# A change to a kernel

A Trainium2 kernel in raw Bass. Each change is traced through the code before it is run; then its result is given, and at the end why.

## The inputs

From the reference program:

~~~python
kernel_name = 'mk_perceiver_d4_seqx_r4_c9b012'
~~~

The reference program's inputs, by name, type and shape:

~~~text
x: float32 [32, 32, 256]
ctx_768: float32 [32, 257, 192]
L0_xattn_Wq: float32 [256, 256]
L0_xattn_bq: float32 [256]
L0_xattn_Wk: float32 [192, 256]
L0_xattn_bk: float32 [256]
L0_xattn_Wv: float32 [192, 256]
L0_xattn_bv: float32 [256]
L0_xattn_Wo: float32 [256, 256]
L0_xattn_bo: float32 [256]
L0_attn_Wq: float32 [256, 256]
L0_attn_Wk: float32 [256, 256]
L0_attn_Wv: float32 [256, 256]
L0_attn_Wo: float32 [256, 256]
L0_attn_Wqp: float32 [256, 256]
L0_attn_Wkp: float32 [256, 256]
L0_attn_lambda_raw: float32 [16]
L0_ffn_gate_w: float32 [256, 8]
L0_ffn_gate_b: float32 [8]
L0_ffn_w1: float32 [8, 256, 1024]
L0_ffn_b1: float32 [8, 1024]
L0_ffn_w2: float32 [8, 1024, 256]
L0_ffn_b2: float32 [8, 256]
L1_xattn_Wq: float32 [256, 256]
L1_xattn_bq: float32 [256]
L1_xattn_Wk: float32 [192, 256]
L1_xattn_bk: float32 [256]
L1_xattn_Wv: float32 [192, 256]
L1_xattn_bv: float32 [256]
L1_xattn_Wo: float32 [256, 256]
L1_xattn_bo: float32 [256]
L1_attn_w_qkv: float32 [256, 768]
L1_attn_w_out: float32 [256, 256]
L1_attn_b_out: float32 [256]
L1_attn_gamma: float32 [256]
L1_attn_beta: float32 [256]
L1_ffn_gate: float32 [256, 16]
L1_ffn_W1: float32 [16, 256, 512]
L1_ffn_b1: float32 [16, 512]
L1_ffn_W2: float32 [16, 512, 256]
L1_ffn_b2: float32 [16, 256]
L2_xattn_Wq: float32 [256, 512]
L2_xattn_Wk: float32 [192, 512]
L2_xattn_Wv: float32 [192, 512]
L2_xattn_Wo: float32 [512, 256]
L2_xattn_bo: float32 [256]
L2_attn_attention_mask: int32 [4, 512]
L2_attn_ln_attn_g: float32 [256]
L2_attn_ln_attn_b: float32 [256]
L2_attn_Wq: float32 [256, 256]
L2_attn_bq: float32 [256]
L2_attn_Wk: float32 [256, 256]
L2_attn_bk: float32 [256]
L2_attn_Wv: float32 [256, 256]
L2_attn_bv: float32 [256]
L2_attn_ln_conv_g: float32 [256]
L2_attn_ln_conv_b: float32 [256]
L2_attn_conv_w: float32 [256, 64, 4]
L2_attn_conv_b: float32 [256]
L2_attn_ln_boom_g: float32 [256]
L2_attn_ln_boom_b: float32 [256]
L2_attn_Wb: float32 [1024, 256]
L2_attn_bb: float32 [1024]
L2_attn_Wu: float32 [256, 1024]
L2_attn_bu: float32 [256]
L2_ffn_Wr: float32 [256, 8]
L2_ffn_br: float32 [8]
L2_ffn_W1: float32 [8, 256, 256]
L2_ffn_b1: float32 [8, 256]
L2_ffn_W2: float32 [8, 256, 256]
L2_ffn_b2: float32 [8, 256]
L3_xattn_Wq: float32 [256, 256]
L3_xattn_bq: float32 [256]
L3_xattn_Wk: float32 [192, 256]
L3_xattn_bk: float32 [256]
L3_xattn_Wv: float32 [192, 256]
L3_xattn_bv: float32 [256]
L3_attn_Wq: float32 [256, 16, 16]
L3_attn_Wk: float32 [256, 16, 16]
L3_attn_Wv: float32 [256, 16, 16]
L3_attn_Wout: float32 [16, 16, 256]
L3_ffn_qw: float32 [256, 256]
L3_ffn_qb: float32 [256]
L3_ffn_kw: float32 [256, 64]
L3_ffn_kb: float32 [64]
L3_ffn_vw: float32 [256, 64]
L3_ffn_vb: float32 [64]
L3_ffn_ow: float32 [256, 256]
L3_ffn_ob: float32 [256]
L3_ffn_gate_w: float32 [256, 8]
L3_ffn_w1: float32 [8, 256, 512]
L3_ffn_w2: float32 [8, 512, 256]
L3_ffn_norm1_w: float32 [256]
L3_ffn_norm2_w: float32 [256]
~~~

## The kernel

This version passes the check below. Parts that the changes do not touch are left out, as marked.

~~~python
from collections import namedtuple
from contextlib import ExitStack, contextmanager, nullcontext
import numpy as np
import concourse.bass as bass
from concourse import mybir
F32, F32R = mybir.dt.float32, mybir.dt.float32r
ALU = mybir.AluOpType
ACT = mybir.ActivationFunctionType
AX = mybir.AxisListType
ds = bass.ds
P = 128
B, S, D = 32, 32, 256
T = B * S
NT = T // P
BT = P // S
DC = D // P
LK, DK = 257, 192
LP = LK + LK % 2
BANK = 512
LN_EPS = 1e-5
RMS_EPS = 1e-6
NEG = -1.0e30
# ... lines 23 to 42 left out
    out["down8"] = np.tile(8 - np.arange(8), (P, 1)).astype(f)
    out["down16"] = np.tile(16 - np.arange(16), (P, 1)).astype(f)
    out["steps"] = np.tile((P * np.arange(NT)).astype(f), (P, 1))
    out["firsts"] = np.tile((P * np.arange(most_blocks(16, 3) + 1)).astype(f), (P, 1))
    out["spare"] = (np.arange(most_blocks(16, 3))[None, :] * P + p[:, None] + 1 - first_result()).astype(f)
    out["row"] = np.tile(np.arange(P).astype(f), (P, 1))
    out["targets"] = (1 + np.arange(3 * NT)[None, :] * P + p[:, None]).astype(f)
    out["eps"] = np.tile(np.array([LN_EPS, RMS_EPS, LN_EPS ** 2], f), (P, 1))
# ... lines 51 to 62 left out
    turned = np.zeros((B, 2 * P, LK), c.dtype)
    turned[:, 0:DK], turned[:, DK] = c.transpose(0, 2, 1), 1.0
    turned = turned.reshape(NT, BT, 2, P, LK).transpose(3, 0, 2, 1, 4)
# ... lines 66 to 129 left out
    def moe(gate, bias, b1, b2, tiled=True):
# ... lines 131 to 151 left out
def stage(k, names):
    k.stages += 1
    sems = {n: k.nc.alloc_semaphore(name=f"{n}_{k.stages}") for n in names.split()}
    clear_retired(k)
    with k.nc.Block() as block:
        yield block, namedtuple("Semaphores", sems)(**sems)
    k.retired = list(sems.values())
# ... lines 159 to 163 left out
def buffers(k, dtype=F32, **shapes):
    with ExitStack() as ctx:
        k.buffers += 1
        made = {n: ctx.enter_context(k.nc.sbuf_tensor(f"{n}_{k.buffers}", list(s), dtype)) for n, s in shapes.items()}
        yield namedtuple("Buffers", made)(**made)
def fetch_weights(k, sp):
    i = k.fetched
    if i < min(k.fetch_to, len(k.order)):
        k.fetched += 1
        name = k.order[i]
        width = held(k.fields[name])
        sp.dma_start(k.store[:, i % 2, 0:width], k.packed[name][:, 0:width]).then_inc(k.weights_loaded[i % 2], 16)
FIELDS = "wq wk wv wo bq bk bv bo wqp wkp lam gamma gamma2 beta conv cb g1 b1 g2 b2 g3 b3 gate gb"
FAR = ("ctx_turned", "ctx_rows", "ctx_tails")
# ... lines 178 to 182 left out
    views, at = {}, 0
# ... lines 184 to 194 left out
    return Weights(at=(k.weights_loaded[i % 2], 16 * (i // 2 + 1)), **views)
def place(k, name, wanted):
    at = 0
# ... lines 198 to 202 left out
def keep_awake(k, bank, n):
    for _ in range(n):
        k.nc.tensor.matmul(bank, k.ident, k.consts[:, 0:bank.shape[1]], start=True, stop=True)
def spread(ap, n, axis):
    shape = list(ap.shape)
    return ap.unsqueeze(axis).broadcast_to(shape[:axis] + [n] + shape[axis:])
# ... lines 209 to 213 left out
        def _(sp):
            for pair in range(NT // 2):
                sp.dma_start(k.x[:, 2 * pair:2 * pair + 2, :], k.in_x[:, 2 * pair:2 * pair + 2, :]).then_inc(x_loaded[pair], 16)
            sp.dma_start(k.consts[:], k.in_const).then_inc(s.consts_loaded, 16)
            fetch_weights(k, sp)
            sp.wait_ge(s.consts_loaded, 16)
        @block.scalar
        def _(act):
            act.wait_ge(s.consts_loaded, 16)
            nc.scalar.activation(k.warm[:], k.eps[:, 0:1], ACT.Sqrt)
        @block.vector
        def _(dve):
            for t in range(NT):
                dve.wait_ge(x_loaded[t // 2], 16)
                nc.vector.bn_stats(k.stats[:, t, :], k.x[:, t, :]).then_inc(s.noted, 1)
            for t in range(NT):
                dve.wait_ge(s.noted, t + 1)
                nc.vector.bn_aggr(k.mv[:, t, :], k.stats[:, t, :])
def load_early(k, sp, s, early, ahead=()):
# ... lines 233 to 251 left out
def prepare(k, src, z, ht=None, padded=None, jobs=(), token_major=(), gain=None, shift=None, w_at=None,
# ... lines 253 to 264 left out
    total = {e: owner.count(e) for e in ("act", "dve")}
    rank = [owner[:n].count(owner[n]) for n in range(len(units))]
    BANKS = 4
# ... lines 268 to 292 left out
        def _(sp):
            load_early(k, sp, s, early, ahead)
            if diagonal is not None:
                sp.wait_ge(s.diagonal_cleared, 2)
                for q in range(2):
                    sp.wait_ge(*taken(len(units) - 2 + q, 0))
                spread_values(k, sp, *diagonal, 0, s.values_kept)
# ... lines 300 to 553 left out
        def _(pe):
            for t in range(NT):
                for c in range(DC):
                    last = nc.tensor.transpose(k.ps[:, t // 2, (t % 2) * D + c * P:(t % 2) * D + (c + 1) * P],
                                               src[:, c, t * P:(t + 1) * P], k.ident)
                if t % 2:
                    last.then_inc(s.turned, 1)
        @block.scalar
        def _(act):
            nc.scalar.activation(k.warm[:], k.eps[:, 0:1], ACT.Sqrt)
        @block.vector
        def _(dve):
            def note(q):
                dve.wait_ge(s.added, q + 1)
                for t in range(2 * q, 2 * q + 2):
                    nc.vector.bn_stats(k.stats[:, t, :], dst[:, t, :]).then_inc(s.noted, 1)
            for q in range(NT // 2):
                dve.wait_ge(s.turned, q + 1)
                nc.vector.tensor_tensor(dst[:, 2 * q:2 * q + 2, :], adds[:, 2 * q:2 * q + 2, :],
                                        k.ps[:, q, :].rearrange("p (t d) -> p t d", d=D), ALU.add).then_inc(s.added, 1)
                if q:
                    note(q - 1)
            note(NT // 2 - 1)
            for t in range(NT):
                dve.wait_ge(s.noted, t + 1)
                nc.vector.bn_aggr(k.mv[:, t, :], k.stats[:, t, :])
def cross_attention(k, w, qt, given, clamp=None):
    nc = k.nc
    KB, VB, OB, SB, TB = 0, 2, 3, 4, 0
    TAIL, ONE = 2 * P, 16
# ... lines 584 to 887 left out
            def note(group):
                dve.wait_ge(s.y_added, group + 1)
                nc.vector.bn_stats(k.stats[:, group, :], k.x[:, group, :]).then_inc(s.noted, 1)
            def settle(group):
                dve.wait_ge(s.noted, group + 1)
                nc.vector.bn_aggr(k.mv[:, group, :], k.stats[:, group, :])
# ... lines 894 to 946 left out
def absorbed_attention(k, w, qt, given, rows):
# ... lines 948 to 950 left out
    SB, TB, CB, UB, QB, XB = 0, 2, 3, 4, 5, 7
# ... lines 952 to 962 left out
        def _(sp):
            with sp.Fori(0, B // 2 - 1) as it:
                for par in range(2):
                    n = 2 * it + par
                    sp.wait_ge(s.ctx_low, n + 1)
                    sp.wait_ge(s.ctx_split, n + 1)
                    sp.dma_start(given.c[:, par], k.ctx[ds(n + 2, 1)].rearrange("a p c l -> (a p) c l")).then_inc(ctx_loaded[par], 16)
                    sp.wait_ge(s.u_done, n + 1)
                    sp.dma_start(given.rows[:, par].unsqueeze(1), rows[:, ds(n + 2, 1)]).then_inc(rows_loaded[par], 16)
# ... lines 972 to 1202 left out
            def note(group):
                dve.wait_ge(s.y_added, group + 1)
                nc.vector.bn_stats(k.stats[:, ds(group, 1), :].rearrange("p a n -> p (a n)"),
                                   k.x[:, ds(group, 1), :].rearrange("p a d -> p (a d)")).then_inc(s.noted, 1)
            def settle(group):
                dve.wait_ge(s.noted, group + 1)
                nc.vector.bn_aggr(k.mv[:, group, :], k.stats[:, group, :])
# ... lines 1210 to 1252 left out
def self_attention(k, w, sets, kx, v, vx, into, causal=False, relu=False, scale=0.25, after=None):
    nc = k.nc
    SB, TB, PB, OB, YB = 0, 4, 5, 6, 7
    ONE = 16
# ... lines 1257 to 1268 left out
        return sum(len(spreads(engine, j)) for j in range(i + 1))
# ... lines 1270 to 1282 left out
        def _(sp):
            if len(sets) == 1:
                spread_values(k, sp, v, vx, 1, s.values_kept)
# ... lines 1286 to 1520 left out
def phase_features(k, w, qk, ph, amp, sn, cs, diagonal):
# ... lines 1522 to 1525 left out
    with stage(k, names) as (block, s), \
            buffers(k, f=[P, 2, DC, T], rms=[P, 2, 2, P], heads=[P, 4, 8, 16], eps=[P, 1], half=[P, 1], lam=[P, 2, DC]) as b:
        @block.gpsimd
        def _(pool):
            for g in range(4):
                rows = slice(g * 32, (g + 1) * 32)
                nc.gpsimd.tensor_copy(b.heads[rows].rearrange("p q h d -> p (q h) d"),
                                      spread(k.ident[rows, rows], 16, 2)).then_inc(s.heads_set, 1)
            pool.wait_ge(s.heads_set, 4)
            clear_diagonal(k, *diagonal, s.diagonal_cleared)
        @block.sync
        def _(sp):
            for half, kept in enumerate((s.kept0, s.kept1)):
                sp.wait_ge(s.diagonal_cleared, half + 2)
                spread_values(k, sp, *diagonal, half, kept)
# ... lines 1541 to 1628 left out
        def _(pe):
            def sums(u):
# ... lines 1631 to 1654 left out
def gate(k, w, n_exp, top, kind, comb, comb_t):
    nc = k.nc
    E = n_exp
    CAP = int(1.25 * T * top / E)
    W = NT * E
    down = k.down8 if E == 8 else k.down16
    mm_name = "step exp_done mask_ready spread_done comb_ready turned"
    with stage(k, mm_name) as (block, s), \
# ... lines 1663 to 1665 left out
        def _(pe):
            if kind in ("sequence", "capacity"):
                pe.wait_ge(s.mask_ready, 1)
                flat = b.mask[:].rearrange("p t e -> p (t e)")
# ... lines 1670 to 1683 left out
        def _(act):
            if kind != "sequence":
                act.wait_ge(s.step, EXP_AT[kind])
                nc.scalar.activation(b.pr[:], b.pr[:], ACT.Exp,
                                     scale=-1.0 if kind == "capacity" else 1.0).then_inc(s.exp_done, 1)
            if comb_t is not None:
                act.wait_ge(s.turned, 1)
                nc.scalar.copy(comb_t[:].rearrange("e (a n) -> e a n", a=2), k.ps[0:E, 2:4, :])
        @block.vector
        def _(dve):
            steps = [0]
            def step(ins):
                steps[0] += 1
                ins.then_inc(s.step, 1)
                dve.wait_ge(s.step, steps[0])
            def over_experts(a):
                return spread(a[:], E, 2)
            dve.wait_ge(*w.at)
            logits = k.ps[:, 6, 0:W].rearrange("p (t e) -> p t e", e=E)
# ... lines 1703 to 1746 left out
            if kind == "capacity":
                step(nc.vector.tensor_tensor(b.pr[:], b.pr[:], over_experts(b.rs), ALU.mult))
                dve.wait_ge(s.spread_done, 1)
                ranks = k.ps[:, 1, 0:W].rearrange("p (t e) -> p t e", e=E)
# ... lines 1751 to 1755 left out
def ffn(k, w, n_exp, hid, w1, w2, func, comb, comb_t, into, b1=None, row_bias=None, also=None, raw=None):
    nc = k.nc
    HC = hid // P
    RING = 4
# ... lines 1760 to 1764 left out
    with stage(k, names) as (block, s), \
# ... lines 1766 to 1772 left out
        def slot(j, h):
# ... lines 1774 to 1791 left out
        def _(pe):
            def hidden(it, j, h):
                if h == 0 and j % 2 == 0:
                    pe.wait_ge(s.w1_split, 2 * it + j // 2 + 1)
                pe.wait_ge(s.g_ready, chunk(it, j, h) + 1)
                for t, (p1, p2) in enumerate(TERMS):
                    for c in range(DC):
                        mm = nc.tensor.matmul(k.ps[:, slot(j, h), :], r.w1[:, j // 2, p1, c, h * P:(h + 1) * P],
                                              r.x[:, p2, c, (j % 2) * 512:(j % 2 + 1) * 512],
                                              start=t == 0 and c == 0, stop=t == 2 and c == DC - 1)
                mm.then_inc(s.h_done, 1)
            def outputs(it, j, h):
# ... lines 1804 to 1895 left out
        def _(dve):
# ... lines 1897 to 1931 left out
            def note(it, j):
                for t in range(4):
                    tile = j % 2 * 4 + t
                    dve.wait_ge(s.y_free, 4 * (4 * it + j) + t + 1 + 4)
                    nc.vector.bn_stats(k.stats[:, tile, :], into[:, tile, :]).then_inc(s.noted, 1)
                for t in range(4):
                    tile = j % 2 * 4 + t
                    dve.wait_ge(s.noted, tile + 1)
                    nc.vector.bn_aggr(k.mv[:, tile, :], k.stats[:, tile, :])
# ... lines 1941 to 1958 left out
def mixture(k, w, n_exp, hid, top, kind, w1, w2, func, b1, into, finish=None):
    nc = k.nc
    E, HC = n_exp, hid // P
    CAP = int(1.25 * T * top / E)
    W = NT * E
    NB = most_blocks(E, top)
    NC = NB + NB % 2
    down = k.down8 if E == 8 else k.down16
    XB, HB, YB, IB = 0, 2, 6, 2
# ... lines 1968 to 1970 left out
    with stage(k, names) as (block, s), \
            buffers(k, l=[P, NT, E], r=[P, NT, E], eq=[P, NT, E], pick=[P, top, NT, E], pr=[P, NT, E],
                    own=[P, top, NT, E], m=[P, NT], m1=[P, NT], sm=[P, NT], rs=[P, NT], total=[P, E], over=[P, E, NT],
                    count=[P, E], end=[P, E], slot=[P, NT, E], valid=[P, NT, E], held=[P, top, NT], lost=[P, top, NT],
# ... lines 1975 to 1982 left out
        w1_loaded, w2_loaded = [s.w1_loaded0, s.w1_loaded1], [s.w2_loaded0, s.w2_loaded1]
# ... lines 1984 to 1986 left out
        def hidden_bank(par, h):
            return k.ps[:, HB + (h % 4 if HC >= 4 else 2 * par + h), 0:P]
# ... lines 1989 to 2028 left out
        def _(pe):
# ... lines 2030 to 2036 left out
            spare = k.ps[:, HB + 3, 0:D]
# ... lines 2038 to 2040 left out
            flat = r_.mask[:].rearrange("p t e -> p (t e)")
# ... lines 2042 to 2059 left out
            def hidden(n, par, turns, first):
# ... lines 2061 to 2069 left out
            def outputs(n, par, turns, first):
                pe.wait_ge(w2_loaded[par], 16 * (turns + 1))
                if not first:
                    pe.wait_ge(s.y_ready, n - 1)
                for h in range(HC):
                    pe.wait_ge(s.g_ready, n * HC + h + 1)
                    mm = nc.tensor.matmul(k.ps[:, YB + par, 0:D], b.g[:, par, h, :], b.w2[:, par, h, :],
                                          start=h == 0, stop=h == HC - 1)
                mm.then_inc(s.y_done, 1)
# ... lines 2079 to 2084 left out
            def biases():
                for t in range(NT):
                    bank = k.ps[:, HB + t // 2, t % 2 * D:(t % 2 + 1) * D]
# ... lines 2088 to 2107 left out
        def _(act):
            def body(n, par, turns):
                if b1 is not None:
                    act.wait_ge(b1_loaded[par], 16 * (turns + 1))
                for h in range(HC):
                    act.wait_ge(s.h_done, n * HC + h + 1)
                    if b1 is not None:
                        nc.scalar.activation(b.g[:, par, h, :], hidden_bank(par, h), func,
                                             bias=b.b1[:, par, h:h + 1]).then_inc(s.g_ready, 1)
                    else:
                        nc.scalar.activation(b.g[:, par, h, :], hidden_bank(par, h), func).then_inc(s.g_ready, 1)
            nc.scalar.copy(r_.ones[:], k.ones)
            nc.scalar.copy(r_.before[:], k.before).then_inc(s.rounded, 1)
# ... lines 2121 to 2130 left out
            act.wait_ge(sent[0], 16 * ((NB + 1) // 2))
            act.wait_ge(sent[1], 16 * (NB // 2))
            for t in range(1, NT, 2):
                act.dma_start(b.back[:, t], result_rows(t)).then_inc(returned[t], 16)
            if finish is not None:
                for t in range(NT):
                    act.wait_ge(s.summed, (t // 2 * 2) * top + 2 * top - 1 + t % 2)
# ... lines 2138 to 2141 left out
                    if t % 4 == 3:
                        act.wait_ge(s.squared, t + 1)
                        nc.scalar.activation(fin.root[:, t - 3:t + 1], fin.mean[:, t - 3:t + 1], ACT.Sqrt,
                                             bias=k.eps[:, 1:2]).then_inc(s.rooted, 1)
        @block.gpsimd
        def _(pool):
            def gather(n):
                nc.gpsimd.indirect_dma_start(b.x[:, n % 4, :], None, k.rows,
                                             bass.IndirectOffsetOnAxis(ap=u.token[:, n:n + 1], axis=0)).then_inc(x_loaded[n % 4], 16)
# ... lines 2151 to 2164 left out
        def _(dve):
            steps = [0]
            def step(ins):
                steps[0] += 1
                ins.then_inc(s.step, 1)
                dve.wait_ge(s.step, steps[0])
            def over_experts(a):
                return spread(a[:], E, 2)
# ... lines 2173 to 2175 left out
            logits = k.ps[:, 6, 0:W].rearrange("p (t e) -> p t e", e=E)
# ... lines 2177 to 2183 left out
            left, best = f.l, f.m1
            for n in range(top):
# ... lines 2186 to 2194 left out
                if n < top - 1:
                    step(nc.vector.scalar_tensor_tensor(f.r[:], f.pick[:, n], NEG, left[:], ALU.mult, ALU.add))
                    left = f.r
            dve.sem_inc(s.mask_ready, 1)
            dve.wait_ge(s.ranks_done, 1)
            ranks = k.ps[:, 1, 0:W].rearrange("p (t e) -> p t e", e=E)
            by_tile = k.ps[:, 7, 0:W].rearrange("p (t e) -> p e t", e=E)
# ... lines 2202 to 2227 left out
            for n in range(top):
                nc.vector.tensor_tensor(r_.hot[:, n], spread(k.row, NT, 1), spread(f.lo[:, n], P, 2),
                                        ALU.is_equal).then_inc(s.hot_ready, 1)
# ... lines 2231 to 2234 left out
            dve.sem_inc(s.experts_ready, 1)
# ... lines 2236 to 2265 left out
            def body(n, par, turns, first=False, last=False):
# ... lines 2267 to 2270 left out
                dve.wait_ge(s.y_done, n + 1)
                nc.vector.tensor_copy(b.y[:, par, :], k.ps[:, YB + par, 0:D]).then_inc(s.y_ready, 1)
            if b1 is not None:
                dve.wait_ge(s.comb_turned, 1)
                mask = k.tile8 if E == 8 else k.head8[:, 24:32]
# ... lines 2276 to 2285 left out
            for pair in range(0, NT, 2):
                if b1 is not None:
                    dve.wait_ge(s.bias_done, pair + 2)
                for n in range(top):
                    for t in (pair, pair + 1):
                        if n == 0:
                            dve.wait_ge(returned[t], 16)
                        else:
                            dve.wait_ge(s.summed, pair * top + 2 * n - 1 + t - pair)
                        sofar = into[:, t, :]
                        if n == 0 and b1 is not None:
                            sofar = k.ps[:, HB + t // 2, t % 2 * D:(t % 2 + 1) * D]
                        nc.vector.scalar_tensor_tensor(into[:, t, :], b.back[:, t, n, :], f.share[:, n, t:t + 1], sofar,
                                                       ALU.mult, ALU.add).then_inc(s.summed, 1)
                if finish is None:
                    for t in (pair, pair + 1):
                        dve.wait_ge(s.summed, pair * top + 2 * top - 1 + t - pair)
                        nc.vector.bn_stats(k.stats[:, t, :], into[:, t, :]).then_inc(s.noted, 1)
            if finish is None:
                for t in range(NT):
                    dve.wait_ge(s.noted, t + 1)
                    nc.vector.bn_aggr(k.mv[:, t, :], k.stats[:, t, :])
            if finish is not None:
                def scale(t):
                    if t % 4 == 0:
                        dve.wait_ge(s.rooted, t // 4 + 1)
                        nc.vector.reciprocal(fin.inverse[:, t:t + 4], fin.root[:, t:t + 4]).then_inc(s.inverted, 1)
                        dve.wait_ge(s.inverted, t // 4 + 1)
                    nc.vector.scalar_tensor_tensor(into[:, t, :], into[:, t, :], fin.inverse[:, t:t + 1], finish,
                                                   ALU.mult, ALU.mult).then_inc(s.scaled, 1)
                dve.wait_ge(s.summed, NT * top)
                scale(0)
                for t in range(NT):
                    if t + 1 < NT:
# ... lines 2320 to 2325 stand in the diff
    with stage(k, "conv_done") as (block, s):
        @block.tensor
        def _(pe):
            pe.wait_ge(*w.at)
            for m in range(DC):
                for half in range(2):
                    for j in range(taps):
                        mm = nc.tensor.matmul(k.ps[:, 2 * m + half, :], w.conv[:, m, j, :],
                                              hp[:, m, half * 16:(half + 1) * 16, j:j + S], start=j == 0, stop=j == taps - 1)
                    mm.then_inc(s.conv_done, 1)
        @block.scalar
        def _(act):
            for t in range(NT):
                nc.scalar.activation(once[:, t, :], twice[:, t, :], ACT.Copy, scale=k.std2[:, t:t + 1])
            for q in (0, 2):
                act.wait_ge(s.conv_done, q + 1)
                nc.scalar.activation(ct[:, q // 2, 0:512], k.ps[:, q, :], ACT.Identity, bias=w.cb[:, q // 2:q // 2 + 1])
        @block.vector
        def _(dve):
            for q in (1, 3):
                dve.wait_ge(s.conv_done, q + 1)
                nc.vector.tensor_scalar(ct[:, q // 2, 512:1024], k.ps[:, q, :], w.cb[:, q // 2:q // 2 + 1], None, ALU.add)
def pool_keys(k, q, key, v, into):
    nc = k.nc
    PAIRS = NT // 2
    with stage(k, "queries_averaged keys_ready keys_averaged values_ready added noted") as (block, s), \
# ... lines 2352 to 2365 left out
        def _(act):
            nc.scalar.activation(k.warm[:], k.eps[:, 0:1], ACT.Sqrt)
        @block.vector
        def _(dve):
# ... lines 2370 to 2373 left out
            def add(pair):
                dve.wait_ge(s.values_ready, pair + 1)
                tiles = into[:, 2 * pair:2 * pair + 2, :]
                nc.vector.tensor_tensor(tiles, tiles, b.values[:, 2 * pair:2 * pair + 2, :], ALU.add).then_inc(s.added, 1)
            def note(pair):
                dve.wait_ge(s.added, pair + 1)
                for t in range(2 * pair, 2 * pair + 2):
                    nc.vector.bn_stats(k.stats[:, t, :], into[:, t, :]).then_inc(s.noted, 1)
# ... lines 2382 to 2394 left out
            for t in range(NT):
                dve.wait_ge(s.noted, t + 1)
                nc.vector.bn_aggr(k.mv[:, t, :], k.stats[:, t, :])
def wide_cross_attention(k, w, ht, given, turned, rows):
    nc = k.nc
    SB, PB, UB, XB, OB, QB = 0, 1, 2, 3, 4, 5
    SLOTS, REST = 3, DK + 1 - P
    names = ("loaded0 loaded1 loaded2 cleared padded q_done q_ready scores_done max_ready probs_ready tail_spread "
             "rsum_ready turned pt_ready u_done u_ready u_turned ut_ready o_done added noted")
    with stage(k, names) as (block, s), \
# ... lines 2405 to 2408 left out
        def _(sp):
            for i in range(NT - SLOTS):
                slot = i % SLOTS
                sp.wait_ge(s.u_done, i + 1)
                sp.dma_start(given.c0[:, slot], turned[:, i + SLOTS, 0]).then_inc(loaded[slot], 16)
                sp.dma_start(given.c1[:, slot], turned[0:REST, i + SLOTS, 1]).then_inc(loaded[slot], 16)
                sp.dma_start(given.rows[:, slot], rows[:, i + SLOTS]).then_inc(loaded[slot], 16)
        @block.gpsimd
        def _(pool):
            nc.gpsimd.memset(b.pb[:], 0.0).then_inc(s.cleared, 1)
            nc.gpsimd.memset(b.u[:, DK + 1:2 * P], 0.0).then_inc(s.padded, 1)
            nc.gpsimd.memset(b.u[:, DK:DK + 1], 1.0).then_inc(s.padded, 1)
        @block.tensor
        def _(pe):
# ... lines 2423 to 2430 left out
            def scores(i):
                slot = i % SLOTS
                if i >= SLOTS:
                    pe.wait_ge(loaded[slot], 48 * (i // SLOTS))
# ... lines 2435 to 2442 left out
            def turn_probs(i):
# ... lines 2444 to 2446 left out
                nc.tensor.transpose(k.ps[:, PB, 2 * P:3 * P], b.pb[:], k.ident).then_inc(s.turned, 1)
            def weighted_context(i):
                slot = i % SLOTS
# ... lines 2450 to 2463 left out
            def outputs(i):
                pe.wait_ge(s.ut_ready, i + 1)
                for c in range(2):
                    mm = nc.tensor.matmul(k.ps[:, OB, 0:D], b.ut[:, c, :], w.wv[:, c, :], start=c == 0, stop=c == 1)
                mm.then_inc(s.o_done, 1)
# ... lines 2469 to 2483 left out
        def _(act):
            def take_queries(i):
                act.wait_ge(s.q_done, i + 1)
                nc.scalar.activation(b.q0[:, i % 2, :], k.ps[:, QB + i % 2, 0:P], ACT.Identity, bias=given.bqk[:, 0:1])
                nc.scalar.activation(b.q1[:, i % 2, :], k.ps[0:REST, QB + i % 2, P:2 * P], ACT.Identity,
                                     bias=given.bqk[0:REST, 1:2]).then_inc(s.q_ready, 1)
            def exponentials(i):
                act.wait_ge(s.max_ready, i + 1)
                nc.scalar.activation(b.p[:], k.ps[:, SB, 0:LK], ACT.Exp, bias=b.nmax[:, 0:1],
                                     accum_out=b.sums[:, i % 2:i % 2 + 1]).then_inc(s.probs_ready, 1)
# ... lines 2494 to 2510 left out
        def _(dve):
            def maxima(i):
                dve.wait_ge(s.scores_done, i + 1)
                nc.vector.tensor_reduce(b.nmax[:], k.ps[:, SB, 0:LK], AX.X, ALU.max, negate=True).then_inc(s.max_ready, 1)
            def spread_tails(i):
                dve.wait_ge(s.probs_ready, i + 1)
                nc.vector.tensor_scalar(b.pb[:, 0:BT], k.seq4, b.p[:, 2 * P:LK], None, ALU.mult).then_inc(s.tail_spread, 1)
                nc.vector.reciprocal(b.rsum[:, i % 2:i % 2 + 1], b.sums[:, i % 2:i % 2 + 1]).then_inc(s.rsum_ready, 1)
            def take_turned(i):
                dve.wait_ge(s.turned, i + 1)
# ... lines 2521 to 2524 left out
            def add(i):
                dve.wait_ge(s.o_done, i + 1)
                nc.vector.tensor_tensor(k.x[:, i, :], k.x[:, i, :], k.ps[:, OB, 0:D], ALU.add).then_inc(s.added, 1)
            def note(i):
                dve.wait_ge(s.added, i + 1)
                nc.vector.bn_stats(k.stats[:, i, :], k.x[:, i, :]).then_inc(s.noted, 1)
            def settle(i):
                dve.wait_ge(s.noted, i + 1)
                nc.vector.bn_aggr(k.mv[:, i, :], k.stats[:, i, :])
            maxima(0)
            dve.wait_ge(s.cleared, 1)
# ... lines 2536 to 2551 left out
def build(nc, args, packed, fields, order):
    k = Core()
    k.nc, k.stages, k.buffers, k.retired = nc, 0, 0, []
# ... lines 2555 to 2559 left out
    with ExitStack() as ctx:
        def sb(name, *shape):
            return ctx.enter_context(nc.sbuf_tensor(f"{name}_sb", list(shape), F32))
        k.x = sb("x", P, NT, D)
        k.z = sb("z", P, NT, D)
        k.ht = sb("ht", P, DC, T)
        k.store = sb("store", P, 2, max(held(fields[name]) for name in order))
        k.consts = sb("consts", P, int(k.in_const.shape[1]))
        k.stats, k.mv, k.warm = sb("stats", P, NT, 6), sb("mv", P, NT, 2), sb("warm", P, 1)
        k.std2 = sb("std2", P, NT)
        made, at = constants(), 0
# ... lines 2571 to 2573 left out
        k.ident, k.head8, k.seq4, k.causal, k.first = (
            made[n] for n in ("ident", "head8", "seq4", "causal", "first"))
        k.before, k.ones, k.down8, k.down16, k.mean = (made[n] for n in ("before", "ones", "down8", "down16", "mean"))
        k.eps = made["eps"]
# ... lines 2578 to 2580 left out
        k.steps, k.firsts, k.spare = (made[n] for n in ("steps", "firsts", "spare"))
        k.row, k.targets, k.dump = made["row"], made["targets"], first_result()
        k.rows = nc.dram_tensor("rows", (T, D), F32).ap()
        k.values = nc.dram_tensor("values", (T, 16 * 17), F32).ap()
        k.results = nc.dram_tensor("results", (k.dump + 3 * T, D), F32).ap()
        k.ps = ctx.enter_context(nc.psum_tensor("ps", [P, 8, BANK], F32))
# ... lines 2587 to 2597 left out
        for name in order:
# ... lines 2599 to 2610 left out
            if name in ("L0_xattn", "L1_xattn"):
                with buffers(k, qt=[P, DC, T], c=[P, 3, 2, LP], t0=[P, B], t1=[DK - P, B], vt=[P, NT, 16, 17]) as b:
                    prepare(k, k.x, k.z, jobs=[(b.qt, w.wq, w.bq, 0.25)], w_at=w.at,
                            early=[(b.t0[:], k.ctx_t0), (b.t1[:], k.ctx_t1)] + [(b.c[:, n], k.ctx[n]) for n in range(3)],
                            clear_early=[b.vt[:]], known=True)
                    cross_attention(k, w, b.qt, b, clamp=1.0e4 if name == "L1_xattn" else None)
            if name in ("L1_attn", "L3_attn", "L3_gqa"):
                with buffers(k, qt=[P, DC, T], kt=[P, DC, T], v=[P, NT, 16, 17], vx=[P, NT, BT, 4, 4, 17],
                             kx=[P, 2, 1, DC, 4, P]) as b:
                    prepare(k, k.x, k.z, jobs=[(b.qt, w.wq, w.bq, 1.0), (b.kt, w.wk, w.bk, 1.0)],
                            token_major=[(b.v, w.wv, w.bv)], w_at=w.at, known=True, diagonal=(b.v, b.vx))
                    self_attention(k, w, [(b.qt, b.kt)], b.kx, b.v, b.vx, k.x if name == "L3_attn" else k.z,
                                   causal=name == "L3_attn", relu=name == "L1_attn",
                                   after={"L1_attn": "added", "L3_gqa": "turned"}.get(name))
            if name == "L0_attn":
                with buffers(k, qk=[P, 2, DC, T], v=[P, NT, 16, 17], vx=[P, NT, BT, 4, 4, 17], far=[P, 4, DC, T]) as b:
                    ph, amp = b.far[:, 0:2], b.far[:, 2:4]
                    prepare(k, k.x, k.z, jobs=[(b.qk[:, 0], w.wq, None, 1.0), (b.qk[:, 1], w.wk, None, 1.0),
                                               (ph[:, 0], w.wqp, None, 1.0), (ph[:, 1], w.wkp, None, 1.0)],
                            token_major=[(b.v, w.wv, None)], w_at=w.at, known=True)
                    with buffers(k, sn=[P, 2, DC, T], cs=[P, 2, DC, T]) as f:
                        phase_features(k, w, b.qk, ph, amp, f.sn, f.cs, (b.v, b.vx))
                        kx = b.far[:].rearrange("p u c t -> p (u c t)")[:, 0:2 * 3 * DC * 4 * P].rearrange(
                            "p (s m c h t) -> p s m c h t", s=2, m=3, c=DC, h=4)
                        self_attention(k, w, [(t[:, 0], t[:, 1]) for t in (b.qk, f.sn, f.cs)], kx, b.v, b.vx, k.x, causal=True)
            if name in ("L0_ffn", "L1_ffn", "L2_ffn", "L3_ffn"):
                n_exp, hid, top, kind, func = {
                    "L0_ffn": (8, 1024, 2, "softmax", ACT.Gelu), "L1_ffn": (16, 512, 3, "masked", ACT.Relu),
                    "L2_ffn": (8, 256, 2, "sequence", ACT.Gelu), "L3_ffn": (8, 512, 2, "capacity", ACT.Gelu)}[name]
                biased = name != "L3_ffn"
                w1, w2 = args[f"{name}_w1"], args[f"{name}_w2"]
                if name in SPARSE:
                    if biased:
                        prepare(k, k.x, k.z, ht=k.ht, known=True, w_at=w.at, logits=w.gate)
                    b1 = place(k, name, "b1") if biased else None
# ... lines 2646 to 2657 stand in the diff
                turned, rows, tails = (place(k, name, field) for field in FAR)
                turned = turned.rearrange("p (i c j l) -> p i c j l", i=NT, c=2, j=BT)
                rows = rows.rearrange("p (i j h d) -> p i j h d", i=NT, j=BT, h=2)
                with buffers(k, qk=[P, DC, DK + 1], bqk=[P, DC], c0=[P, 3, BT, LK], c1=[DK + 1 - P, 3, BT, LK],
                             rows=[P, 3, BT, 2, DK], tails=[P, NT, DK]) as b:
                    given = []
                    for n in range(3):
                        given += [(b.c0[:, n], turned[:, n, 0], k.context_ahead[n]),
                                  (b.c1[:, n], turned[0:DK + 1 - P, n, 1], k.context_ahead[n]),
                                  (b.rows[:, n], rows[:, n], k.context_ahead[n])]
                    given.insert(3, (b.tails[:].rearrange("p i d -> p (i d)"), tails, k.context_ahead[0]))
                    prepare(k, k.x, k.z, ht=k.ht, w_at=w.at, fold=(w.wq, w.wk, w.bq, b.qk[:], b.bqk, 1.0 / 16),
                            ahead=given, known=True)
                    wide_cross_attention(k, w, k.ht, b, turned, rows)
            if name == "L2_attn":
                pad = w.conv.shape[2] - 1
                with buffers(k, hn=[P, NT, D]) as b:
                    with buffers(k, hp=[P, DC, B, S + pad], ct=[P, DC, T]) as f:
                        prepare(k, k.x, b.hn, padded=f.hp[:, :, :, pad:], gain=w.g1, shift=w.b1, w_at=w.at, known=True, once=True,
# ... lines 2677 to 2679 left out
                    with buffers(k, raw1=[P, DC, 1024], raw2=[P, 1024 // P, D]) as raw:
                        w1, w2 = args["L2_boom_w1"], args["L2_boom_w2"]
                        with buffers(k, q=[P, NT, 16, 17], key=[P, NT, 16, 17], v=[P, NT, 16, 17]) as f:
# ... lines 2683 to 2692 left out
def kernel(**inputs):
# ... lines 2694 to 2715 left out
    args = {n: nc.dram_tensor(f"in_{n}", a.shape, mybir.dt.from_np(a.dtype), kind="ExternalInput").ap()
            for n, a in arrays.items()}
    args["out_0"] = nc.dram_tensor("out_0", (P, NT, D), F32, kind="ExternalOutput").ap()
# ... lines 2719 to 2721 left out
~~~

## The check

Each version is built for the chip and then run in the instruction-level simulator with its race detector on. The run must end, and the outputs must be finite and agree with the reference within bounds. A version can fail by a data race, a semaphore race, a deadlock, NaN or inf, wrong values, a read of memory that it has not written, or a refusal by the build. The simulator fills memory that was never written with NaN and refuses most reads of bytes that still belong to an earlier tile.

## Change 1, to the kernel above

~~~diff
--- before.py
+++ after.py
@@ -2320,6 +2320,233 @@
                         scale(t + 1)
                     dve.wait_ge(s.scaled, t + 1)
                     nc.vector.tensor_tensor(k.x[:, t, :], k.x[:, t, :], into[:, t, :], ALU.add).then_inc(s.finished, 1)
+def by_sequence(k, w, n_exp, hid, w1, w2, func, htx, into):
+    nc = k.nc
+    E, HC, TOP, RING = n_exp, hid // P, 2, 4
+    W = NT * E
+    NB = (B * TOP + E * (BT - 1)) // BT
+    HB, YB = 2, 6
+    OUT = (2, 3, 4, 5)
+    names = ("step rounded mask_ready ranks_done experts_ready places_ready seqs_done seqs_ready bias_ready turned turned_ready "
+             "cleared scaled w1_loaded0 w1_loaded1 w1_loaded2 w1_loaded3 w2_loaded0 w2_loaded1 w2_loaded2 w2_loaded3 "
+             "x_pool x_act h_done g_ready y_done added summed y_added noted")
+    with stage(k, names) as (block, s), \
+            buffers(k, l=[P, NT, E], r=[P, NT, E], eq=[P, NT, E], pick=[P, TOP, NT, E], m=[P, NT], first=[P, 1],
+                    total=[P, E], over=[P, E, NT], count=[P, E], end=[P, E], past=[P, NB, E], of=[P, NB], slot=[P, NT, E],
+                    own=[P, TOP, NT, E], at=[P, TOP, NT], places=[P, NB * BT], is_expert=[P, NB, E],
+                    terms=[P, NB, HC, E], bias=[P, NB, HC], turned=[E, T]) as f, \
+            buffers(k, F32R, mask=[P, NT, E], hot=[P, TOP, NT, NB * BT], ids=[P, NT, 2], ones=[P, P], before=[P, P]) as r_, \
+            buffers(k, mybir.dt.int32, expert=[P, NB], seq=[1, NB * BT]) as u, \
+            buffers(k, w1=[P, RING, DC, hid], w2=[P, RING, HC, D], x=[P, 2, DC, P], g=[P, 2, HC, P], sums=[P, DC, S + T]) as b:
+        w1_loaded = [s.w1_loaded0, s.w1_loaded1, s.w1_loaded2, s.w1_loaded3]
+        w2_loaded = [s.w2_loaded0, s.w2_loaded1, s.w2_loaded2, s.w2_loaded3]
+        def hidden_bank(n, h):
+            return k.ps[:, HB + n % 2 * HC + h, 0:P]
+        def positions(engine, n):
+            return nc.values_load_multi_w_load_instructions(u.seq[0:1, n * BT:(n + 1) * BT], engines=(engine,),
+                                                            min_val=0, max_val=B)[1]
+        @block.sync
+        def _(sp):
+            sp.wait_ge(s.experts_ready, 1)
+            for n in range(NB):
+                e = sp.value_load(u.expert[0:1, n:n + 1], min_val=0, max_val=E - 1)
+                if n >= RING:
+                    sp.wait_ge(s.h_done, (n - RING + 1) * HC)
+                sp.dma_start(b.w1[:, n % RING], w1[ds(e, 1)].rearrange("a p c n -> (a p) c n")).then_inc(w1_loaded[n % RING], 16)
+                if n >= RING:
+                    sp.wait_ge(s.y_done, n - RING + 1)
+                sp.dma_start(b.w2[:, n % RING], w2[ds(e, 1)].rearrange("a p h d -> (a p) h d")).then_inc(w2_loaded[n % RING], 16)
+                if n == RING - 1:
+                    fetch_weights(k, sp)
+        @block.tensor
+        def _(pe):
+            def hidden(n):
+                pe.wait_ge(w1_loaded[n % RING], 16 * (n // RING + 1))
+                pe.wait_ge(s.x_pool, 2 * (n + 1))
+                pe.wait_ge(s.x_act, 2 * (n + 1))
+                if n >= 2:
+                    pe.wait_ge(s.g_ready, HC * (n - 1))
+                for h in range(HC):
+                    for c in range(DC):
+                        mm = nc.tensor.matmul(hidden_bank(n, h), b.w1[:, n % RING, c, h * P:(h + 1) * P], b.x[:, n % 2, c, :],
+                                              start=c == 0, stop=c == DC - 1)
+                    mm.then_inc(s.h_done, 1)
+            def outputs(n):
+                pe.wait_ge(w2_loaded[n % RING], 16 * (n // RING + 1))
+                if n >= 2:
+                    pe.wait_ge(s.added, BT * (n - 1))
+                for c in range(DC):
+                    for h in range(HC):
+                        if c == 0:
+                            pe.wait_ge(s.g_ready, HC * n + h + 1)
+                        mm = nc.tensor.matmul(k.ps[:, YB + n % 2, c * P:(c + 1) * P], b.w2[:, n % RING, h, c * P:(c + 1) * P],
+                                              b.g[:, n % 2, h, :], start=h == 0, stop=h == HC - 1)
+                mm.then_inc(s.y_done, 1)
+            spare = k.ps[:, HB + 3, 0:D]
+            keep_awake(k, spare, 6)
+            pe.wait_ge(s.rounded, 3)
+            pe.wait_ge(s.mask_ready, 1)
+            flat = r_.mask[:].rearrange("p t e -> p (t e)")
+            nc.tensor.matmul(k.ps[:, 1, 0:W], r_.ones[:], flat, start=True, stop=True)
+            nc.tensor.matmul(k.ps[:, 0, 0:W], r_.before[:], flat, start=True, stop=False)
+            for t in range(NT - 1):
+                mm = nc.tensor.matmul(k.ps[:, 0, (t + 1) * E:W], r_.ones[:], spread(r_.mask[:, t, :], NT - 1 - t, 1),
+                                      start=False, stop=t == NT - 2)
+            mm.then_inc(s.ranks_done, 1)
+            for t in range(NT):
+                for n in range(TOP):
+                    mm = nc.tensor.matmul(k.ps[0:E, HB + t // 4, t % 4 * P:(t % 4 + 1) * P], f.pick[:, n, t, :], k.first,
+                                          start=n == 0, stop=n == TOP - 1)
+            mm.then_inc(s.turned, 1)
+            keep_awake(k, spare, 6)
+            for n in range(TOP):
+                pe.wait_ge(s.places_ready, n + 1)
+                for t in range(NT):
+                    mm = nc.tensor.matmul(k.ps[0:2, YB + 1, 0:NB * BT], r_.ids[:, t, :], r_.hot[:, n, t, :],
+                                          start=n == 0 and t == 0, stop=n == TOP - 1 and t == NT - 1)
+            mm.then_inc(s.seqs_done, 1)
+            keep_awake(k, spare, 4)
+            pe.wait_ge(s.turned_ready, 1)
+            pe.wait_ge(s.seqs_ready, 1)
+            hidden(0)
+            for n in range(NB):
+                if n + 1 < NB:
+                    hidden(n + 1)
+                outputs(n)
+            for t in range(NT):
+                bank = k.ps[:, OUT[t // 2], t % 2 * D:(t % 2 + 1) * D]
+                if t == 0:
+                    pe.wait_ge(s.g_ready, HC * NB)
+                if t == 0:
+                    pe.wait_ge(s.added, BT * NB)
+                for c in range(DC):
+                    nc.tensor.matmul(bank[:, c * P:(c + 1) * P], f.turned[:, t * P:(t + 1) * P], w.b2[0:E, c * P:(c + 1) * P],
+                                     start=True, stop=False)
+                    mm = nc.tensor.matmul(bank[:, c * P:(c + 1) * P], b.sums[:, c, S + t * P:S + (t + 1) * P], k.ident,
+                                          start=False, stop=True)
+                mm.then_inc(s.summed, 1)
+        @block.scalar
+        def _(act):
+            def gather(n):
+                seqs = positions(mybir.EngineType.Activation, n)
+                if n >= 2:
+                    act.wait_ge(s.h_done, HC * (n - 1))
+                for j in range(2, BT):
+                    nc.scalar.copy(b.x[:, n % 2, :, j * S:(j + 1) * S], htx[:, :, ds(seqs[j] * S, S)]).then_inc(s.x_act, 1)
+            act.wait_ge(s.turned, 1)
+            nc.scalar.copy(f.turned[:].rearrange("e (a n) -> e a n", a=2), k.ps[0:E, HB:HB + 2, :]).then_inc(s.turned_ready, 1)
+            nc.scalar.activation(k.warm[:], k.eps[:, 0:1], func)
+            act.wait_ge(s.cleared, 1)
+            act.wait_ge(s.seqs_ready, 1)
+            gather(0)
+            gather(1)
+            act.wait_ge(s.bias_ready, 1)
+            for n in range(NB):
+                if n >= 2:
+                    act.wait_ge(s.y_done, n - 1)
+                for h in range(HC):
+                    act.wait_ge(s.h_done, HC * n + h + 1)
+                    nc.scalar.activation(b.g[:, n % 2, h, :], hidden_bank(n, h), func,
+                                         bias=f.bias[:, n, h:h + 1]).then_inc(s.g_ready, 1)
+                if n + 2 < NB:
+                    gather(n + 2)
+            nc.scalar.activation(k.warm[:], k.eps[:, 0:1], ACT.Sqrt)
+        @block.gpsimd
+        def _(pool):
+            nc.gpsimd.memset(htx[:, :, 0:S], 0.0).then_inc(s.cleared, 1)
+            nc.gpsimd.memset(b.sums[:].rearrange("p c t -> p (c t)"), 0.0).then_inc(s.cleared, 1)
+            pool.wait_ge(s.cleared, 2)
+            pool.wait_ge(s.seqs_ready, 1)
+            for n in range(NB):
+                seqs = positions(mybir.EngineType.Pool, n)
+                if n >= 2:
+                    pool.wait_ge(s.h_done, HC * (n - 1))
+                for j in range(2):
+                    nc.gpsimd.tensor_copy(b.x[:, n % 2, :, j * S:(j + 1) * S], htx[:, :, ds(seqs[j] * S, S)]).then_inc(s.x_pool, 1)
+        @block.vector
+        def _(dve):
+            steps = [0]
+            def step(ins):
+                steps[0] += 1
+                ins.then_inc(s.step, 1)
+                dve.wait_ge(s.step, steps[0])
+            def over_experts(a):
+                return spread(a[:], E, 2)
+            step(nc.vector.tensor_reduce(f.first[:], k.first, AX.X, ALU.add))
+            nc.vector.tensor_scalar(r_.ones[:], k.ones, f.first[:, 0:1], None, ALU.mult).then_inc(s.rounded, 1)
+            nc.vector.tensor_scalar(r_.before[:], k.before, f.first[:, 0:1], None, ALU.mult).then_inc(s.rounded, 1)
+            for n in range(2):
+                ins = nc.vector.tensor_scalar(r_.ids[:, :, n], k.targets[:, 0:NT], float(S - 1), f.first[:, 0:1], ALU.add, ALU.mult)
+            ins.then_inc(s.rounded, 1)
+            nc.vector.tensor_scalar(f.places[:], k.row[:, 0:NB * BT], float(S), None, ALU.mult).then_inc(s.scaled, 1)
+            dve.wait_ge(*w.at)
+            logits = k.ps[:, 6, 0:W].rearrange("p (t e) -> p t e", e=E)
+            step(nc.vector.tensor_tensor(f.l[:], logits, spread(w.gb, NT, 1), ALU.add))
+            left = f.l
+            for n in range(TOP):
+                step(nc.vector.tensor_reduce(f.m[:], left[:], AX.X, ALU.max))
+                step(nc.vector.tensor_tensor(f.eq[:], left[:], over_experts(f.m), ALU.is_equal))
+                step(nc.vector.tensor_tensor(f.eq[:], f.eq[:], spread(k.down8, NT, 1), ALU.mult))
+                step(nc.vector.tensor_reduce(f.m[:], f.eq[:], AX.X, ALU.max))
+                step(nc.vector.tensor_tensor(f.pick[:, n], f.eq[:], over_experts(f.m), ALU.is_equal))
+                if n == 0:
+                    step(nc.vector.scalar_tensor_tensor(f.r[:], f.pick[:, n], NEG, left[:], ALU.mult, ALU.add))
+                    left = f.r
+            nc.vector.tensor_tensor(r_.mask[:], f.pick[:, 0], f.pick[:, 1], ALU.add).then_inc(s.mask_ready, 1)
+            dve.wait_ge(s.ranks_done, 1)
+            ranks = k.ps[:, 0, 0:W].rearrange("p (t e) -> p t e", e=E)
+            by_tile = k.ps[:, 1, 0:W].rearrange("p (t e) -> p e t", e=E)
+            step(nc.vector.tensor_reduce(f.total[:], by_tile, AX.X, ALU.add))
+            step(nc.vector.tensor_tensor(f.over[:], spread(f.total[:], NT, 2), spread(k.steps, E, 1), ALU.is_gt))
+            step(nc.vector.tensor_reduce(f.count[:], f.over[:], AX.X, ALU.add))
+            step(nc.vector.tensor_scalar(f.count[:], f.count[:], float(P), None, ALU.mult))
+            step(nc.vector.tensor_tensor_scan(f.end[:], k.ones[:, 0:E], f.count[:], 0.0, ALU.mult, ALU.add))
+            step(nc.vector.tensor_tensor(f.past[:], spread(f.end[:], NB, 1), spread(k.firsts[:, 0:NB], E, 2), ALU.is_le))
+            step(nc.vector.tensor_reduce(f.of[:], f.past[:], AX.X, ALU.add))
+            step(nc.vector.tensor_scalar(f.of[:], f.of[:], float(E - 1), None, ALU.min))
+            nc.vector.tensor_copy(u.expert[:], f.of[:]).then_inc(s.experts_ready, 1)
+            step(nc.vector.tensor_tensor(f.count[:], f.end[:], f.count[:], ALU.subtract))
+            step(nc.vector.tensor_tensor(f.slot[:], ranks, spread(f.count[:], NT, 1), ALU.add))
+            step(nc.vector.tensor_tensor(f.own[:], f.pick[:], spread(f.slot[:], TOP, 1), ALU.mult))
+            step(nc.vector.tensor_reduce(f.at[:], f.own[:], AX.X, ALU.add))
+            dve.wait_ge(s.scaled, 1)
+            for n in range(TOP):
+                nc.vector.tensor_tensor(r_.hot[:, n], spread(f.places[:], NT, 1), spread(f.at[:, n], NB * BT, 2),
+                                        ALU.is_equal).then_inc(s.places_ready, 1)
+            dve.wait_ge(s.seqs_done, 1)
+            nc.vector.tensor_scalar(u.seq[:], k.ps[0:1, YB + 1, 0:NB * BT], 1.0 / (S * S), None, ALU.mult).then_inc(s.seqs_ready, 1)
+            step(nc.vector.tensor_tensor(f.is_expert[:], spread(f.of[:], E, 2), spread(k.row[:, 0:E], NB, 1), ALU.is_equal))
+            step(nc.vector.tensor_tensor(f.terms[:], spread(f.is_expert[:], HC, 2), spread(w.b1.rearrange("p e h -> p h e"), NB, 1),
+                                         ALU.mult))
+            nc.vector.tensor_reduce(f.bias[:], f.terms[:], AX.X, ALU.add).then_inc(s.bias_ready, 1)
+            dve.wait_ge(s.cleared, 2)
+            dve.wait_ge(s.seqs_ready, 1)
+            for n in range(NB):
+                seqs = positions(mybir.EngineType.DVE, n)
+                dve.wait_ge(s.y_done, n + 1)
+                y = k.ps[:, YB + n % 2, 0:D].rearrange("p (c t) -> p c t", c=DC)
+                for j in range(BT):
+                    if n or j:
+                        dve.wait_ge(s.added, n * BT + j)
+                    tile = b.sums[:, :, ds(seqs[j] * S, S)]
+                    nc.vector.tensor_tensor(tile, tile, y[:, :, j * S:(j + 1) * S], ALU.add).then_inc(s.added, 1)
+            def note(t):
+                dve.wait_ge(s.y_added, t + 1)
+                nc.vector.bn_stats(k.stats[:, t, :], into[:, t, :]).then_inc(s.noted, 1)
+            def settle(t):
+                dve.wait_ge(s.noted, t + 1)
+                nc.vector.bn_aggr(k.mv[:, t, :], k.stats[:, t, :])
+            for t in range(NT):
+                bank = k.ps[:, OUT[t // 2], t % 2 * D:(t % 2 + 1) * D]
+                dve.wait_ge(s.summed, t + 1)
+                nc.vector.scalar_tensor_tensor(into[:, t, :], bank, 1.0 / TOP, into[:, t, :], ALU.mult, ALU.add).then_inc(s.y_added, 1)
+                if t >= 1:
+                    note(t - 1)
+                if t >= 2:
+                    settle(t - 2)
+            note(NT - 1)
+            settle(NT - 2)
+            settle(NT - 1)
 def convolve(k, w, hp, ct, twice, once):
     nc = k.nc
     taps = w.conv.shape[2]
@@ -2646,12 +2873,9 @@
                     mixture(k, w, n_exp, hid, top, kind, w1, w2, func, b1, k.x if biased else k.z,
                             finish=None if biased else gain)
                     continue
-                with buffers(k, raw1=[P, DC, hid], raw2=[P, hid // P, D]) as raw:
-                    early = [(raw.raw1[:], w1[0]), (raw.raw2[:], w2[0])]
-                    prepare(k, k.x, k.z, ht=k.ht, early=early, known=True, w_at=w.at, logits=w.gate)
-                    with buffers(k, comb=[P, NT, n_exp], comb_t=[n_exp, T]) as b:
-                        gate(k, w, n_exp, top, kind, b.comb, b.comb_t)
-                        ffn(k, w, n_exp, hid, w1, w2, func, b.comb, b.comb_t, k.x, b1=w.b1.rearrange("p e h -> p (e h)"), raw=raw)
+                with buffers(k, htx=[P, DC, S + T]) as b:
+                    prepare(k, k.x, k.z, ht=b.htx[:, :, S:], known=True, w_at=w.at, logits=w.gate)
+                    by_sequence(k, w, n_exp, hid, w1, w2, func, b.htx, k.x)
             if name == "L3_gqa":
                 gain = w.gamma2
             if name == "L3_xattn":
~~~

### Trace

1. Hunk 1 adds `by_sequence`: new SBUF buffers (fp32, F32R, int32), PSUM banks 0 and 1 (ranks), 2 to 5 (hidden, `turned`, `spare`, OUT), 6 and 7 (logits, sequence ids, y), 31 semaphores, and register-indexed copies. Hunk 2 replaces `gate` + `ffn` and the `raw` early loads by `htx=[P, DC, S + T]`, `prepare(..., ht=b.htx[:, :, S:])` and `by_sequence`. For `L2_ffn`: E=8, hid=256, HC=2, BT=4, NB=(64+24)//4=22, NB*BT=88, W=64.

2. Space. Per partition `w1` 8 KiB, `w2` 8 KiB, `x` and `g` 2 KiB each, `sums` and `htx` 8448 B each, `hot` 5632 B, `turned` 4 KiB. This replaces the removed `raw` and `ffn` buffers, and the attention stages with `qk`, `vx`, `far`, `sn`, `cs` hold far more. Space is not the concern.

3. Operands. F32R matmuls pair `r_.ones`/`r_.before` with `r_.mask` and `r_.ids` with `r_.hot`; all are written by VectorE into F32R tiles. GpSimd touches only `htx`, `b.sums`, `b.x` in SBUF. Each VectorE instruction reads at most one PSUM tensor. `w.b2` is not in the printed `FIELDS`; the lines that make `Weights` are left out, as is the builder's handling of `values_load_multi_w_load_instructions`.

4. Gating banks. `spare` is bank 5; logits are bank 6, read before `mask_ready`. Banks 0 and 1 are read after `ranks_done`. The `turned` matmuls write banks 2 and 3, columns `t % 4 * P`; each tile's two matmuls finish their group before the next `start=True`, so clearing bits harms nothing. ScalarE reads banks 2 and 3 after `turned`, while `keep_awake` writes bank 5. `f.pick` was stepped before `mask_ready`. Bank 7 takes the ids after `places_ready`; VectorE reads it after `seqs_done`. `hidden(0)` stands behind `turned_ready` and `seqs_ready`, which frees banks 2, 3 and 7.

5. Hidden ring. `hidden_bank(n, h)` is 2 + (n%2)*2 + h: banks 2,3 for even n, 4,5 for odd n. `hidden(2)` needs `g_ready >= 2`, the two activations of block 0. `hidden(21)` needs 40, all of block 19. Writers of `b.x` slot n%2 need `h_done >= HC*(n-1)`: for n=2 that is 2, block 0 consumed. `b.g` slot reuse needs `y_done >= n - 1`, so `outputs(n-2)` is complete. Weight ring: `w1` slot 0 for n=4 needs `h_done >= 2`, `w2` needs `y_done >= 1`; each slot has one semaphore and one DMA in flight. Orders hold.

6. Does the loop deadlock? PE order is hidden(0), hidden(1), outputs(0), hidden(2). `hidden(2)` needs `x_act >= 6`; ScalarE issues `gather(2)` after block 0's activations, needing `h_done >= 2`. `outputs(2)` needs `added >= 4`, which VectorE gives after `y_done >= 1`. SP at n=4 needs `y_done >= 1`, which needs only slot 0 of `w2`. No cycle appears.

7. y banks. `outputs(n)` writes bank 6 + n%2 after `added >= BT*(n-1)`, the four adds of block n-2. VectorE reads after `y_done >= n + 1`, which fires on the last matmul, and matmuls complete in program order. While VectorE reads bank 6, PE writes bank 7 or a hidden bank. The adds into `b.sums` are chained by `added`, and `cleared >= 2` covers the memset.

8. `cleared`. ScalarE does `act.wait_ge(s.cleared, 1)` for the `htx[:, :, 0:S]` memset, the first of two GpSimd increments. Could the second memset meet it first? Both increments come from one engine's queue; the first is the one meant, and ScalarE's read comes long after, behind `seqs_ready`. A small doubt remains, lower than what follows.

9. Routing values. `targets[p, t] = 1 + 128t + p`; on the first row of a sequence, p=32j, so `ids = 32(seq+1)` times `first`. `hot` matches on all 32 rows of the sequence if they share a slot, and only the first row contributes, giving 32(seq+1), while the scale is `1/(S*S)` = 1/1024. If `f.first`, the row sum of `k.first`, is 32 on first rows, `ids` is 1024(seq+1), the scale fits, ranks are multiples of 32, and `places = 32*row` matches. That agrees with `k.first` as a broadcasting matrix in the `turned` matmul. The definition of `first` is left out; the counts are consistent with it.

10. Final sum. PE writes `bank = k.ps[:, OUT[t // 2], t % 2 * D:(t % 2 + 1) * D]`. Its only waits are at `t == 0`: `g_ready >= 44` and `added >= 88`. Tile 0 goes to bank 2, columns 0:256, then `mm.then_inc(s.summed, 1)`. Tile 1 goes to bank 2, columns 256:512, with no wait. VectorE does `dve.wait_ge(s.summed, t + 1)`: for t=0 it needs 1, then reads bank 2, columns 0:256, all 128 partitions. Is anything holding PE's four matmuls of tile 1 until that read ends, or holding the read until `summed` is 2? PE never waits on `y_added`, and VectorE's wait value is 1. The same holds at t=2 (bank 3, `summed >= 3`, tile 3 being written), t=4 (bank 4) and t=6 (bank 5, `summed >= 7`, tile 7 being written). Odd tiles are safe: at t=7 the wait is 8.

11. The Trainium skill, "PSUM — Partial Sum Buffer", states that two engines on the same bank and quadrant at once collide even on disjoint columns, and that guarding goes by bank, not address. The passing code follows that: its transposes into `k.ps[:, t // 2, ...]` increment only `if t % 2`, and `mixture` waits `bias_done >= pair + 2` before reading either half. The new code releases the reader half a bank early, so the TensorE write of tile t+1 and the VectorE read of tile t are unordered on one bank.

12. Remaining places. In each 128-column group the bias matmul has `start=True` and the `sums` matmul adds directly after, so values are right. `note` and `settle` wait `y_added` and `noted` with t+1. `k.warm` is written twice on ScalarE with many waited instructions between. Two unsynchronised writes to `r_.ids` touch different elements.

13. Forecast. Loop waits, banks and counts close; the unseen helper lines and the `cleared` wait stay minor doubts. The missing order of steps 10 and 11 exists on every schedule, for four banks, and is first met at tile 0 in bank 2. The version is expected to fail with a PSUM bank conflict, a data race.

Verdict before the run: it fails with a data race (chance of passing: 12 in 100).

### Result

The version failed with a data race.

~~~text
PsumBankConflict: PSUM bank conflict (core 0): DVE READ(ps) and the earlier PE WRITE(ps) both use PSUM bank 2, partitions 0-31, and nothing orders them: the earlier instruction is PE instruction #9228 and engine DVE is only synchronized with PE instructions through #9224.
Prior Instruction I-18352 :  PE Matmult out=[dt.float32@ps_set+1408:[[4096, 128], [1, 128]]] in=[dt.float32@consts_sb_set:[[1116, 128], [1, 128]], dt.float32@sums_62_set+1216:[[2112, 128], [1, 128]]] start_tensor_calc=False stop_tensor_calc=True tile_size=(128, 128) tile_position=(0, 0)  update:S[summed_25]++1
Current Instruction I-22397 : DVE TensorScalarPtr wait:S[summed_25]>=1 out=[dt.float32@x_sb_set:[[2048, 128], [1, 256]]] in=[dt.float32@ps_set+1024:[[4096, 128], [1, 256]], 0.5, dt.float32@x_sb_set:[[2048, 128], [1, 256]]] op0=AluOpType.mult reverse0=False op1=AluOpType.add reverse1=False apply_transpose=False is_tensor_scalar_addr=False is_scalar_tensor_tensor=True is_tensor_tensor_scan=False negate_second_output=False  update:S[y_added_25]++1
~~~

## Trying a fix

Steps 10 and 11 found this fault. PE #9228 writes `ps` +1408, tile 1's second half of bank 2; the DVE read at +1024 waits only `summed >= 1`, ordering it through #9224. The wait must count both tiles of the bank.

~~~diff
--- before.py
+++ after.py
@@ -2539,5 +2539,5 @@
             for t in range(NT):
                 bank = k.ps[:, OUT[t // 2], t % 2 * D:(t % 2 + 1) * D]
-                dve.wait_ge(s.summed, t + 1)
+                dve.wait_ge(s.summed, t // 2 * 2 + 2)
                 nc.vector.scalar_tensor_tensor(into[:, t, :], bank, 1.0 / TOP, into[:, t, :], ALU.mult, ALU.add).then_inc(s.y_added, 1)
                 if t >= 1:
~~~

The waits become 2, 2, 4, 4, 6, 6, 8, 8, so each bank is read only after both tiles in it are written; `PE` then writes only later banks. All 8 increments come without waiting on `y_added`, so no deadlock arises. A fault in the remaining sums, in the values or in the next stage could still have been hidden by the early stop, but none shows in the printed lines. Chance of passing: 86 in 100.

The patched version passed the check.

The run confirms that waits of 2, 2, 4, 4, 6, 6, 8, 8 order the reads; the patched version was not run on a chip. The patch cures the fault and keeps the whole change. "The wait must count both tiles of the bank" is too strong: a bank per tile, with banks 6, 7, 0 and 1 free by then, would also separate the accesses.

## Why change 1 failed

The rule comes from the Trainium skill, "PSUM — Partial Sum Buffer": two engines on one bank and quadrant at the same time collide even on disjoint columns. On a chip an overlap raises `PSUM_COLLISION` and can give the reader wrong data. Before the change `by_sequence` and its final sum did not exist; the printed code that packs two tiles into a bank releases its reader by pairs.

The trace in hindsight. Steps 10 and 11 decided it. Step 1 says "31 semaphores"; `names` lists 30. Step 3 says "`w.b2` is not in the printed `FIELDS`"; `b2` stands there after `g2`. Step 3 also says GpSimd "touches only `htx`, `b.sums`, `b.x`"; `positions` loads `u.seq` for it too. Step 6 says that `y_done >= 1` "needs only slot 0 of `w2`"; `hidden(0)`, `hidden(1)` and the activations of block 0 come before it as well, so slots 0 and 1 of `w1` are needed too. SP's loads for `n < RING` wait only for `experts_ready`, so no cycle follows. Step 9 rested on the left-out definition of `first`, and step 2 on no total; the patched version, with the same lines and buffers, passed the check, which settles both. The `cleared >= 1` wait of step 8 is unchanged there and the simulator accepts it; on a chip it is not run.

To carry over. When a change packs several matmul outputs into one PSUM bank, check that every TensorE write and every access by another engine in the same bank and quadrant are ordered, even on disjoint columns: either the reader's wait covers the write, or the write waits for the reader.
